# A change to a kernel

A Trainium2 kernel in raw Bass. Each change is traced through the code before it is run; then its result is given, and at the end why.

## The reference

~~~python
import numpy as np
import jax
import jax.numpy as jnp
def _softmax(x, axis=-1):
    return jax.nn.softmax(x, axis=axis)
def _gelu(x):
    return jax.nn.gelu(x, approximate=True)
def _silu(x):
    return jax.nn.silu(x)
def _sigmoid(x):
    return jax.nn.sigmoid(x)
def _layernorm(x, axis=-1, eps=1e-05):
    m = jnp.mean(x, axis=axis, keepdims=True)
    v = jnp.var(x, axis=axis, keepdims=True)
    return (x - m) / jnp.sqrt(v + eps)
def _scatter_add(tgt, idx, src, axis=0):
    return tgt.at[idx].add(src)
def _segment_sum(src, seg, n):
    return jax.ops.segment_sum(src, seg, n)
kernel_name = 'mk_adj_preln_d1_adj_r2_ef0f2d'
def setup_inputs(seed: int=0):
    np.random.seed(seed)
    _w = jnp.asarray
    def _rec_inputs():
        import jax
        import jax.numpy as jnp
        _gk = jax.random.key(seed)
        x = -0.0005207 + 1.001 * jax.random.normal(jax.random.fold_in(_gk, 1), (8192, 128), jnp.float32)
        _w = (1.0 + jnp.arange(8192, dtype=jnp.float32)) ** (-0.5)
        _w = _w / _w.mean()
        _pij = jnp.clip(0.000244141 * _w[:, None] * _w[None, :], 0.0, 1.0)
        _a = jax.random.uniform(jax.random.fold_in(_gk, 2), (8192, 8192)) < _pij
        _a = jnp.logical_or(_a, jnp.eye(8192, dtype=bool))
        _af = _a.astype(jnp.float32)
        _af = _af * jax.random.uniform(jax.random.fold_in(_gk, 3), (8192, 8192), jnp.float32, 0.05, 1)
        adj = _af
        return (x, adj)
    x, adj = _rec_inputs()
    def _L0_gnn_setup():
        import jax, jax.numpy as jnp
        import numpy as np
        ALPHA = 0.1
        N, F = (8192, 128)
        key = jax.random.key(seed)
        k1, k2, k3 = jax.random.split(key, 3)
        x = jax.random.normal(k1, (N, F), dtype=jnp.float32)
        adj = jax.random.uniform(k2, (N, N), dtype=jnp.float32)
        h = jax.random.normal(k3, (N, F), dtype=jnp.float32)
        return {'x': x, 'adj': adj, 'h': h}
    _L0_gnn_all = _L0_gnn_setup()
    _L0_gnn_in = {k: v for k, v in _L0_gnn_all.items() if k in ('h',)}
    del _L0_gnn_all
    return {'x': x, 'adj': adj, 'L0_gnn_h': _L0_gnn_in['h']}
def reference(x, adj, L0_gnn_h):
    import jax
    import jax.numpy as jnp
    def _L0_gnn_ref(x, adj, h):
        import jax, jax.numpy as jnp
        import numpy as np
        ALPHA = 0.1
        N, F = (8192, 128)
        return (1.0 - ALPHA) * (adj @ x) + ALPHA * h
    h = jnp.maximum(_layernorm(x, axis=-1), 0.0)
    x = x + _L0_gnn_ref(h, adj, L0_gnn_h)
    return x
_drawn_inputs = setup_inputs
def setup_inputs(seed=0):
    import zlib
    import numpy as np
    out = dict(_drawn_inputs(seed))
    spreads = {}
    factors = {}
    for name, (base, spread) in spreads.items():
        noise = np.random.default_rng([zlib.crc32(name.encode()), seed]).standard_normal(out[name].shape)
        drawn = base * np.exp(spread * noise) if base else spread * noise
        out[name] = jnp.asarray(drawn.astype(out[name].dtype))
    for name, factor in factors.items():
        out[name] = (out[name] * factor).astype(out[name].dtype)
    return out
~~~

## The kernel

This version passes the check below. Lines that stand in the diff are not repeated here, as marked.

~~~python
from contextlib import ExitStack
import concourse.bass as bass
from concourse import mybir
F32 = mybir.dt.float32
F32R = mybir.dt.float32r
ALU = mybir.AluOpType
ACT = mybir.ActivationFunctionType
ALPHA = 0.1
EPS = 1e-05
P = 128
BM = 512
TILES_U = 4
SPLIT = (3, 3)
TILES_G = TILES_U * len(SPLIT)
SPLIT_G = sum(SPLIT)
FIRST = 10
RING = 8
# ... lines 18 to 23 stand in the diff
    GROUPS, F = x_t.shape[0], x_t.shape[1]
    BLOCKS, UNITS = adj_t.shape[0], adj_t.shape[1]
    KT = GROUPS * TILES_G
    BT = BM // P
    LAPS = UNITS // RING
# ... lines 29 to 38 stand in the diff
        def sb(name, shape, dt=F32):
            return ctx.enter_context(nc.sbuf_tensor(name, shape, dt))
        def sem(name):
            return ctx.enter_context(nc.semaphore(name))
        x_sb = sb("x_sb", [P, X_RING * TILES_G, P])
        plain_h = sb("plain_h", [P, KT - N_ALL, F])
        h1_sb = sb("h1_sb", [P, N_ALL, F], F32R)
        h2_sb = sb("h2_sb", [P, N_ALL, F], F32R)
        e_sb = sb("e_sb", [P, N_ALL, F], F32R)
        adj_sb = sb("adj_sb", [P, RING, TILES_U, BM])
        early_h = sb("early_h", [P, EARLY * SPLIT_G, F])
        a1_sb = sb("a1_sb", [P, SLOTS, N_SPLIT, BM], F32R)
        a2_sb = sb("a2_sb", [P, SLOTS, N_SPLIT, BM], F32R)
        d_sb = sb("d_sb", [P, SLOTS, N_SPLIT, BM], F32R)
        base_sb = sb("base_sb", [P, BM])
        xrow_sb = sb("xrow_sb", [P, BM])
        out_sb = sb("out_sb", [P, BM])
# ... lines 56 to 62 stand in the diff
        within = sb("within", [P, TILES_G])
        var = sb("var", [P, TILES_G])
        std = sb("std", [P, TILES_G])
# ... lines 66 to 80 stand in the diff
        identity_ready = sem("identity_ready")
# ... lines 82 to 87 stand in the diff
        scale_ready = sem("scale_ready")
        h_ready = sem("h_ready")
# ... lines 90 to 105 stand in the diff
        @block.sync
        def _(sp):
            def load_x(g):
                if g >= X_RING:
                    sp.wait_ge(rows_ready, (g - X_RING + 1) * (TILES_G // BT))
                at = g % X_RING * TILES_G
                sp.dma_start(x_sb[:, at:at + TILES_G, :], x_t[g]).then_inc(x_loaded[g], 16)
            def load_unit(i, u):
                sp.dma_start(adj_sb[:, u % RING, :, :], adj_t[i, u]).then_inc(adj_loaded[u % RING], 16)
            def load_base(i, group, half):
                sp.dma_start(base_sb[:, :], h_t[i]).then_inc(base_loaded, 16)
                sp.dma_start(xrow_sb[:, :], x_t[group, :, half * BM:(half + 1) * BM]).then_inc(base_loaded, 16)
# ... lines 118 to 134 stand in the diff
                load_unit(i, u)
                if u == RING + 4:
# ... lines 137 to 152 stand in the diff
        def _(pool):
            nc.gpsimd.memset(identity[:, :], 0.0).then_inc(cleared, 1)
            pool.wait_ge(cleared, 1)
            nc.gpsimd.affine_select(out=identity[:, :], in_=identity[:, :], compare_op=ALU.not_equal, fill=1.0,
                                    base=0, pattern=[[-1, P]], channel_multiplier=1).then_inc(identity_ready, 1)
            for g in range(GROUPS):
                pool.wait_ge(e_ready, g + 1)
                part = e_sb[:, g * SPLIT_G:(g + 1) * SPLIT_G, :]
# ... lines 161 to 430 stand in the diff
    from concourse.bass_utils import run_bass_kernel_spmd
    x, adj, h = (np.asarray(a) for a in (x, adj, L0_gnn_h))
    N, F = x.shape
    blocks, units = N // BM, N // (P * TILES_U)
    def transposed(a, rows):
        return np.ascontiguousarray(a.reshape(-1, rows, F).transpose(0, 2, 1))
    arrays = {
        "adj_t": np.ascontiguousarray(adj.reshape(blocks, BM, units, TILES_U, P).transpose(0, 2, 4, 3, 1)),
        "x_t": transposed(x, TILES_G * P),
        "h_t": transposed(h, BM),
    }
    nc = bacc.Bacc("TRN2", target_bir_lowering=False, num_devices=1,
                   dynamic_dma_scratch_size=1024)
    args = [nc.dram_tensor(name, a.shape, F32, kind="ExternalInput").ap() for name, a in arrays.items()]
    out = nc.dram_tensor("out_t", (blocks, F, BM), F32, kind="ExternalOutput").ap()
    gnn_layer(nc, *args, out)
    r = run_bass_kernel_spmd(nc, [arrays], core_ids=[0])
    return np.ascontiguousarray(r.results[0]["out_t"].transpose(0, 2, 1).reshape(N, F))
~~~

## The check

Each version is built for the chip and then run in the instruction-level simulator with its race detector on. The run must end, and the outputs must be finite and agree with the reference within bounds. A version can fail by a data race, a semaphore race, a deadlock, NaN or inf, wrong values, a read of memory that it has not written, or a refusal by the build. The simulator fills memory that was never written with NaN and refuses most reads of bytes that still belong to an earlier tile.

## Change 1, to the kernel above

~~~diff
--- before.py
+++ after.py
@@ -18,6 +18,7 @@
 EARLY = 4
 X_RING = 4
 SLOTS = 2
+ROWS = 3
 HALF = 4096.0
 BELOW = 1.0 - 2.0 ** -13
 def gnn_layer(nc, adj_t, x_t, h_t, out_t):
@@ -29,10 +30,8 @@
     N_SPLIT = SPLIT[0]
     N_ALL = UNITS * N_SPLIT
     assert F == P and UNITS * TILES_U == KT and BLOCKS * BT == KT and UNITS % RING == 0 and UNITS % len(SPLIT) == 0
-    assert SPLIT[0] == SPLIT[1] == TILES_U - 1 and N_SPLIT == 3
-    assert FIRST % SLOTS == 0 and BLOCKS % 2 == 0 and TILES_G * P == 2 * BM
-    def block_of(pair, odd):
-        return pair * 2 + (1 if odd else 2)
+    assert SPLIT[0] == SPLIT[1] == TILES_U - 1 and N_SPLIT == 3 and TILES_G == 2 * BT
+    assert FIRST % SLOTS == 0 and BLOCKS % 2 == 0 and TILES_G * P == 2 * BM and FIRST >= GROUPS
     def split_units(i, u):
         return i * UNITS + (u - FIRST)
     with ExitStack() as ctx:
@@ -56,7 +55,7 @@
         identity = sb("identity", [P, P])
         stats = sb("stats", [P, TILES_G, 6])
         mean2 = sb("mean2", [P, TILES_G])
-        shift = sb("shift", [P, TILES_G])
+        shift = sb("shift", [P, 2, TILES_G])
         gap = sb("gap", [P, TILES_G])
         gap2 = sb("gap2", [P, TILES_G])
         spread = sb("spread", [P, TILES_G])
@@ -66,15 +65,15 @@
         rough = sb("rough", [P, TILES_G])
         square = sb("square", [P, TILES_G])
         error = sb("error", [P, TILES_G])
-        rstd = sb("rstd", [P, TILES_G])
-        large = ctx.enter_context(nc.psum_tensor("large", [P, 2, BM], F32))
+        rstd = sb("rstd", [P, 2, TILES_G])
+        large = ctx.enter_context(nc.psum_tensor("large", [P, BM], F32))
         small = ctx.enter_context(nc.psum_tensor("small", [P, BM], F32))
-        lead = ctx.enter_context(nc.psum_tensor("lead", [P, 5, BM], F32R))
+        lead = ctx.enter_context(nc.psum_tensor("lead", [P, SLOTS * N_SPLIT, BM], F32R))
         def rows(g, k):
-            return lead[:, bass.ds(g % 2 * 2 + k // BT, 1), k % BT * F:(k % BT + 1) * F].bitcast(F32)
+            return lead[:, g % ROWS * 2 + k // BT, k % BT * F:(k % BT + 1) * F].bitcast(F32)
         begin_loaded = sem("begin_loaded")
+        begin_adj = sem("begin_adj")
         x_loaded = [sem(f"x_loaded{g}") for g in range(GROUPS)]
-        end_loaded = sem("end_loaded")
         adj_loaded = [sem(f"adj_loaded{j}") for j in range(RING)]
         rows_ready = sem("rows_ready")
         cleared = sem("cleared")
@@ -82,6 +81,7 @@
         base_loaded = sem("base_loaded")
         unit_used = sem("unit_used")
         ln_step = sem("ln_step")
+        stats_ready = sem("stats_ready")
         var_ready = sem("var_ready")
         std_ready = sem("std_ready")
         rstd_ready = sem("rstd_ready")
@@ -90,16 +90,16 @@
         h1_ready = sem("h1_ready")
         e_ready = sem("e_ready")
         h_split = sem("h_split")
+        lead_ready = sem("lead_ready")
         a1_ready = sem("a1_ready")
         a1_used = sem("a1_used")
-        lead01_ready = sem("lead01_ready")
-        lead2_ready = sem("lead2_ready")
         a2_dve = sem("a2_dve")
         a2_pool = sem("a2_pool")
         d_ready = sem("d_ready")
-        end_small_ready = sem("end_small_ready")
-        small_taken = sem("small_taken")
+        d_used = sem("d_used")
+        base_scaled = sem("base_scaled")
         base_summed = sem("base_summed")
+        large_taken = sem("large_taken")
         out_ready = sem("out_ready")
         stored = sem("stored")
         block = ctx.enter_context(nc.Block())
@@ -118,17 +118,20 @@
             def store(i):
                 sp.wait_ge(out_ready, i)
                 sp.dma_start(out_t[i - 1], out_sb[:, :]).then_inc(stored, 16)
-            x_ahead = {0: [2], 1: [3], 2: [4], 3: [5], 4: [6], 6: [7]}
             half = TILES_G // 2
             sp.dma_start(x_sb[:, 0:half, :], x_t[0, :, 0:half * P]).then_inc(begin_loaded, 16)
             sp.dma_start(x_sb[:, half:TILES_G, :], x_t[0, :, half * P:TILES_G * P]).then_inc(x_loaded[0], 16)
+            half = TILES_U // 2
+            sp.dma_start(adj_sb[:, 0, 0:half, :], adj_t[0, 0, :, 0:half, :]).then_inc(begin_adj, 16)
             load_x(1)
-            for u in range(UNITS):
+            sp.dma_start(adj_sb[:, 0, half:TILES_U, :], adj_t[0, 0, :, half:TILES_U, :]).then_inc(adj_loaded[0], 16)
+            load_x(2)
+            for u in range(1, UNITS):
                 if u >= RING:
                     sp.wait_ge(unit_used, u - RING + 1)
                 load_unit(0, u)
-                for g in x_ahead.get(u, []):
-                    load_x(g)
+                if u + 2 < GROUPS:
+                    load_x(u + 2)
             load_base(0, 0, 0)
             def load_block_unit(i, u, group, half):
                 sp.wait_ge(unit_used, i * UNITS + (u - RING + 1))
@@ -137,16 +140,12 @@
                     store(i)
                     load_base(i, group, half)
             with sp.Fori(0, BLOCKS // 2 - 1) as pair:
-                for odd in (1, 0):
-                    for u in range(UNITS):
-                        load_block_unit(block_of(pair, odd), u, pair if odd else pair + 1, odd)
-            for u in range(UNITS - 1):
+                for u in range(UNITS):
+                    load_block_unit(pair * 2 + 1, u, pair, 1)
+                for u in range(UNITS):
+                    load_block_unit(pair * 2 + 2, u, pair + 1, 0)
+            for u in range(UNITS):
                 load_block_unit(BLOCKS - 1, u, GROUPS - 1, 1)
-            sp.wait_ge(unit_used, BLOCKS * UNITS - RING)
-            half = TILES_U // 2
-            for at, loaded in ((0, adj_loaded[(UNITS - 1) % RING]), (half, end_loaded)):
-                sp.dma_start(adj_sb[:, (UNITS - 1) % RING, at:at + half, :],
-                             adj_t[BLOCKS - 1, UNITS - 1, :, at:at + half, :]).then_inc(loaded, 16)
             store(BLOCKS)
             sp.wait_ge(stored, 16 * (BLOCKS + 1))
         @block.gpsimd
@@ -161,270 +160,282 @@
                 nc.gpsimd.tensor_scalar(part, part.bitcast(F32), HALF, 1.0, ALU.mult, ALU.mult).then_inc(h_split, 1)
             def trailing_parts(i, u):
                 s = u % SLOTS
+                if u == 10:
+                    pool.wait_ge(base_loaded, i * 32 + 32)
                 pool.wait_ge(a1_ready, split_units(i, u) + 1)
                 if not (isinstance(i, int) and i == 0 and u < FIRST + SLOTS):
                     pool.wait_ge(unit_used, i * UNITS + (u - SLOTS + 1))
                 nc.gpsimd.tensor_tensor(a2_sb[:, s, 1:N_SPLIT, :], adj_sb[:, u % RING, 1:N_SPLIT, :],
                                         a1_sb[:, s, 1:N_SPLIT, :].bitcast(F32), ALU.subtract).then_inc(a2_pool, 1)
+            def base(i, u):
+                if u == 10:
+                    nc.gpsimd.tensor_scalar(base_sb[:, :], base_sb[:, :], ALPHA, 1.0,
+                                            ALU.mult, ALU.mult).then_inc(base_scaled, 1)
+                if u == 12:
+                    pool.wait_ge(base_scaled, i + 1)
+                    nc.gpsimd.tensor_tensor(base_sb[:, :], base_sb[:, :], xrow_sb[:, :],
+                                            ALU.add).then_inc(base_summed, 1)
             for u in range(FIRST, UNITS):
                 trailing_parts(0, u)
-            with pool.Fori(1, BLOCKS - 1) as i:
+                base(0, u)
+            with pool.Fori(1, BLOCKS) as i:
                 for u in range(UNITS):
                     trailing_parts(i, u)
-            for u in range(UNITS - 1):
-                trailing_parts(BLOCKS - 1, u)
+                    base(i, u)
         @block.tensor
         def _(pe):
             def turn(g):
                 pe.wait_ge(begin_loaded if g == 0 else x_loaded[g], 16)
-                if g >= 2:
-                    pe.wait_ge(h_ready, (g - 1) * TILES_G)
+                if g >= ROWS:
+                    pe.wait_ge(h_ready, (g - ROWS + 1) * TILES_G)
                 for k in range(TILES_G):
                     if g == 0 and k == TILES_G // 2:
                         pe.wait_ge(x_loaded[0], 16)
                     mm = nc.tensor.transpose(rows(g, k), x_sb[:, g % X_RING * TILES_G + k, :], identity[:, :])
                     if k % BT == BT - 1:
                         mm.then_inc(rows_ready, 1)
-            def stationary(u, k):
-                if k >= N_SPLIT:
-                    return plain_h[:, u * (TILES_U - N_SPLIT) + k - N_SPLIT, :]
-                return early_h[:, u * N_SPLIT % (EARLY * SPLIT_G) + k, :]
+            def early_products(u, k0=0, k1=TILES_U):
+                for k in range(k0, k1):
+                    pe.wait_ge(h_ready, u * TILES_U + k + 1)
+                    if k < N_SPLIT:
+                        tile = early_h[:, u * N_SPLIT % (EARLY * SPLIT_G) + k, :]
+                    else:
+                        tile = plain_h[:, u, :]
+                    mm = nc.tensor.matmul(large[:, :], tile, adj_sb[:, u % RING, k, :],
+                                          start=(u == 0 and k == 0), stop=False)
+                if k1 == TILES_U:
+                    mm.then_inc(unit_used, 1)
+            def plain_product(i, u):
+                pe.wait_ge(adj_loaded[u % RING], i * (16 * LAPS) + 16 * (u // RING + 1))
+                nc.tensor.matmul(large[:, :], plain_h[:, u, :], adj_sb[:, u % RING, N_SPLIT, :],
+                                 start=(u == 0), stop=False)
+            def cross_products(i, u):
+                pe.wait_ge(d_ready, split_units(i, u) + 1)
+                for k in range(N_SPLIT):
+                    mm = nc.tensor.matmul(large[:, :], e_sb[:, u * N_SPLIT + k, :], d_sb[:, u % SLOTS, k, :],
+                                          start=False, stop=(u == UNITS - 1 and k == N_SPLIT - 1))
+                mm.then_inc(d_used, 1)
             def leading_products(i, u, first):
                 pe.wait_ge(a1_ready, split_units(i, u) + 1)
                 for k in range(N_SPLIT):
                     mm = nc.tensor.matmul(small[:, :], h1_sb[:, u * N_SPLIT + k, :], a1_sb[:, u % SLOTS, k, :],
                                           start=(first and k == 0), stop=False)
                 mm.then_inc(a1_used, 1)
-            def trailing_products(i, u, last):
+            def trailing_products(i, u):
                 pe.wait_ge(a2_dve, split_units(i, u) + 1)
                 pe.wait_ge(a2_pool, split_units(i, u) + 1)
                 for k in range(N_SPLIT):
                     mm = nc.tensor.matmul(small[:, :], h2_sb[:, u * N_SPLIT + k, :], a2_sb[:, u % SLOTS, k, :],
-                                          start=False, stop=(last and k == N_SPLIT - 1))
-                return mm
-            def cross_products(i, odd, u, last):
-                pe.wait_ge(d_ready, split_units(i, u) + 1)
-                for k in range(N_SPLIT):
-                    mm = nc.tensor.matmul(large[:, odd, :], e_sb[:, u * N_SPLIT + k, :], d_sb[:, u % SLOTS, k, :],
-                                          start=False, stop=(last and k == N_SPLIT - 1))
-                return mm
-            def plain_products(odd, u, k0, k1=TILES_U):
-                for k in range(k0, k1):
-                    mm = nc.tensor.matmul(large[:, odd, :], stationary(u, k), adj_sb[:, u % RING, k, :],
-                                          start=(u == 0 and k == k0), stop=False)
-                return mm
-            def unit_plain(i, odd, u):
-                pe.wait_ge(adj_loaded[u % RING], i * (16 * LAPS) + 16 * (u // RING + 1))
-                plain_products(odd, u, N_SPLIT)
-            def unit_split(i, odd, u, first, last):
-                leading_products(i, u, first)
-                cross_products(i, odd, u, last)
-                trailing_products(i, u, last).then_inc(unit_used, 1)
-            def begin_block(i, odd):
-                unit_plain(i, odd, 0)
-                unit_plain(i, odd, 1)
-                pe.wait_ge(small_taken, i)
-                unit_split(i, odd, 0, True, False)
-                unit_split(i, odd, 1, False, False)
+                                          start=False, stop=(u == UNITS - 1 and k == N_SPLIT - 1))
+                mm.then_inc(unit_used, 1)
             pe.wait_ge(identity_ready, 1)
             turn(0)
+            pe.wait_ge(begin_adj, 16)
+            early_products(0, 0, TILES_U // 2)
             turn(1)
-            for u in range(UNITS):
-                if 2 <= u + 1 < GROUPS:
-                    turn(u + 1)
-                if u < FIRST:
-                    pe.wait_ge(adj_loaded[u % RING], 16 * (u // RING + 1))
-                    for k in range(TILES_U):
-                        pe.wait_ge(h_ready, u * TILES_U + k + 1)
-                        mm = nc.tensor.matmul(large[:, 0, :], stationary(u, k), adj_sb[:, u % RING, k, :],
-                                              start=(u == 0 and k == 0), stop=False)
-                    mm.then_inc(unit_used, 1)
-                else:
-                    if u % len(SPLIT) == 0:
-                        pe.wait_ge(h_split, u // len(SPLIT) + 1)
-                    unit_plain(0, 0, u)
-                    unit_split(0, 0, u, u == FIRST, u == UNITS - 1)
-            with pe.Fori(0, BLOCKS // 2 - 1) as pair:
-                for odd in (1, 0):
-                    i = block_of(pair, odd)
-                    begin_block(i, odd)
-                    for u in range(2, UNITS):
-                        unit_plain(i, odd, u)
-                        unit_split(i, odd, u, False, u == UNITS - 1)
-                    pe.wait_ge(out_ready, i)
-            i, u = BLOCKS - 1, UNITS - 1
-            begin_block(i, 1)
-            for j in range(2, UNITS - 2):
-                unit_plain(i, 1, j)
-                unit_split(i, 1, j, False, False)
-            unit_plain(i, 1, u - 1)
-            pe.wait_ge(adj_loaded[u % RING], i * (16 * LAPS) + 16 * (u // RING + 1))
-            plain_products(1, u, 0, TILES_U // 2)
-            leading_products(i, u - 1, False)
-            trailing_products(i, u - 1, True).then_inc(end_small_ready, 1)
-            pe.wait_ge(end_loaded, 16)
-            plain_products(1, u, TILES_U // 2).then_inc(unit_used, 1)
-            cross_products(i, 1, u - 1, True).then_inc(unit_used, 1)
+            pe.wait_ge(adj_loaded[0], 16)
+            early_products(0, TILES_U // 2)
+            turn(2)
+            for u in range(1, FIRST):
+                pe.wait_ge(adj_loaded[u % RING], 16 * (u // RING + 1))
+                early_products(u)
+                if u + 2 < GROUPS:
+                    turn(u + 2)
+            for u in range(FIRST, UNITS):
+                if u % len(SPLIT) == 0 or u == FIRST:
+                    pe.wait_ge(h_split, u // len(SPLIT) + 1)
+                plain_product(0, u)
+                cross_products(0, u)
+                leading_products(0, u, u == FIRST)
+                trailing_products(0, u)
+            with pe.Fori(1, BLOCKS) as i:
+                for u in range(UNITS):
+                    if u == 0:
+                        pe.wait_ge(large_taken, i)
+                    plain_product(i, u)
+                    cross_products(i, u)
+                    if u == 0:
+                        pe.wait_ge(out_ready, i)
+                    leading_products(i, u, u == 0)
+                    trailing_products(i, u)
         @block.scalar
         def _(act):
             def deviation(n, k0=0, k1=TILES_G):
                 act.wait_ge(var_ready, n + 1)
                 nc.scalar.activation(std[:, k0:k1], var[:, k0:k1], ACT.Sqrt).then_inc(std_ready, 1)
-            def normalise(g, n, tiles=range(TILES_G)):
-                act.wait_ge(scale_ready, n + 1)
-                for k in tiles:
+            def normalise(g, k0, k1):
+                for k in range(k0, k1):
                     j, t = k // TILES_U, k % TILES_U
                     if t < N_SPLIT:
-                        tile = early_h[:, bass.ds(g % EARLY * SPLIT_G + j * N_SPLIT + t, 1), :]
+                        tile = early_h[:, g % EARLY * SPLIT_G + j * N_SPLIT + t, :]
                     else:
-                        tile = plain_h[:, bass.ds(g * (TILES_G - SPLIT_G) + j, 1), :]
-                    nc.scalar.activation(tile, rows(g, k), ACT.Relu,
-                                         scale=rstd[:, k:k + 1], bias=shift[:, k:k + 1]).then_inc(h_ready, 1)
+                        tile = plain_h[:, g * (TILES_G - SPLIT_G) + j, :]
+                    nc.scalar.activation(tile, rows(g, k), ACT.Relu, scale=rstd[:, g % 2, k:k + 1],
+                                         bias=shift[:, g % 2, k:k + 1]).then_inc(h_ready, 1)
             def leading_h(g):
                 act.wait_ge(h_ready, g * TILES_G + TILES_G)
-                nc.scalar.activation(h1_sb[:, bass.ds(g * SPLIT_G, SPLIT_G), :],
-                                     early_h[:, bass.ds(g % EARLY * SPLIT_G, SPLIT_G), :], ACT.Copy,
+                nc.scalar.activation(h1_sb[:, g * SPLIT_G:(g + 1) * SPLIT_G, :],
+                                     early_h[:, g % EARLY * SPLIT_G:(g % EARLY + 1) * SPLIT_G, :], ACT.Copy,
                                      scale=BELOW / HALF).then_inc(h1_ready, 1)
             deviation(0, 0, BT)
-            normalise(0, 0, range(BT))
+            act.wait_ge(scale_ready, 1)
+            normalise(0, 0, BT)
             deviation(1, BT, TILES_G)
-            normalise(0, 1, range(BT, TILES_G))
-            with act.Fori(1, EARLY) as g:
-                deviation(g + 1)
-                leading_h(g - 1)
-                normalise(g, g + 1)
-            with act.Fori(EARLY, GROUPS) as g:
-                deviation(g + 1)
-                leading_h(g - 1)
-                act.wait_ge(unit_used, (g - EARLY + 1) * len(SPLIT))
-                normalise(g, g + 1)
-            leading_h(GROUPS - 1)
+            act.wait_ge(scale_ready, 2)
+            normalise(0, BT, TILES_G)
+            deviation(2)
+            leading_h(0)
+            for g in range(1, GROUPS):
+                if g >= EARLY:
+                    act.wait_ge(unit_used, (g - EARLY + 1) * len(SPLIT))
+                act.wait_ge(scale_ready, g + 2)
+                normalise(g, 0, TILES_G - 2)
+                if g < GROUPS - 1:
+                    deviation(g + 2)
+                normalise(g, TILES_G - 2, TILES_G)
+                leading_h(g)
             def leading_part(i, u):
                 s, count = u % SLOTS, split_units(i, u) + 1
-                begun = not (isinstance(i, int) and i == 0)
+                reused = not (isinstance(i, int) and i == 0 and u < FIRST + SLOTS)
                 act.wait_ge(adj_loaded[u % RING], i * (16 * LAPS) + 16 * (u // RING + 1))
-                if begun or u >= FIRST + SLOTS:
+                if reused:
+                    act.wait_ge(a2_dve, count - SLOTS)
+                nc.scalar.activation(lead[:, s * N_SPLIT:(s + 1) * N_SPLIT, :], adj_sb[:, u % RING, 0:N_SPLIT, :],
+                                     ACT.Copy, scale=BELOW).then_inc(lead_ready, 1)
+                if reused:
                     act.wait_ge(a1_used, count - SLOTS)
                     act.wait_ge(a2_pool, count - SLOTS)
                 nc.scalar.activation(a1_sb[:, s, :, :], adj_sb[:, u % RING, 0:N_SPLIT, :],
                                      ACT.Copy, scale=BELOW).then_inc(a1_ready, 1)
-                if begun or u >= FIRST + SLOTS:
-                    act.wait_ge(a2_dve, count - SLOTS)
-                nc.scalar.activation(lead[:, s * 2:s * 2 + 2, :], adj_sb[:, u % RING, 0:2, :],
-                                     ACT.Copy, scale=BELOW).then_inc(lead01_ready, 1)
-                if begun or u >= FIRST + 1:
-                    act.wait_ge(d_ready, count - 1)
-                nc.scalar.activation(lead[:, 4:5, :], adj_sb[:, u % RING, 2:3, :],
-                                     ACT.Copy, scale=BELOW).then_inc(lead2_ready, 1)
             for u in range(FIRST, UNITS):
                 leading_part(0, u)
-            with act.Fori(1, BLOCKS - 1) as i:
+            with act.Fori(1, BLOCKS) as i:
                 for u in range(UNITS):
                     leading_part(i, u)
-            for u in range(UNITS - 1):
-                leading_part(BLOCKS - 1, u)
         @block.vector
         def _(dve):
             dve.sem_inc(stored, 16)
-            def normalisation(g, n, k0=0, k1=TILES_G):
-                STEPS = 6
-                for k in range(k0, k1):
-                    if k % BT == 0:
-                        dve.wait_ge(rows_ready, g * (TILES_G // BT) + (k // BT + 1))
-                    last = nc.vector.bn_stats(stats[:, k, :], rows(g, k))
-                last.then_inc(ln_step, 1)
+            STEPS = 5
+            def statistics(g, k):
+                if k % BT == 0:
+                    dve.wait_ge(rows_ready, g * (TILES_G // BT) + (k // BT + 1))
+                done = nc.vector.bn_stats(stats[:, k, :], rows(g, k))
+                if k == TILES_G - 1 or (g == 0 and k == BT - 1):
+                    done.then_inc(stats_ready, 1)
+            def sums(n, k0=0, k1=TILES_G):
+                s = stats[:, k0:k1, :]
+                dve.wait_ge(stats_ready, n + 1)
+                nc.vector.tensor_tensor(gap[:, k0:k1], s[:, :, 1], s[:, :, 4], ALU.subtract)
+                nc.vector.tensor_tensor(spread[:, k0:k1], s[:, :, 2], s[:, :, 5], ALU.add)
+                nc.vector.tensor_tensor(mean2[:, k0:k1], s[:, :, 1], s[:, :, 4], ALU.add).then_inc(ln_step, 1)
+            def variance(n, k0=0, k1=TILES_G):
                 dve.wait_ge(ln_step, n * STEPS + 1)
-                nc.vector.tensor_tensor(gap[:, k0:k1], stats[:, k0:k1, 1], stats[:, k0:k1, 4], ALU.subtract)
-                nc.vector.tensor_tensor(spread[:, k0:k1], stats[:, k0:k1, 2], stats[:, k0:k1, 5], ALU.add)
-                nc.vector.tensor_tensor(mean2[:, k0:k1], stats[:, k0:k1, 1], stats[:, k0:k1, 4],
-                                        ALU.add).then_inc(ln_step, 1)
-                dve.wait_ge(ln_step, n * STEPS + 2)
                 nc.vector.tensor_scalar(within[:, k0:k1], spread[:, k0:k1], 1.0 / F, EPS, ALU.mult, ALU.add)
                 nc.vector.scalar_tensor_tensor(gap2[:, k0:k1], gap[:, k0:k1], 0.25, gap[:, k0:k1],
                                                ALU.mult, ALU.mult).then_inc(ln_step, 1)
-                dve.wait_ge(ln_step, n * STEPS + 3)
+                dve.wait_ge(ln_step, n * STEPS + 2)
                 nc.vector.tensor_tensor(var[:, k0:k1], within[:, k0:k1], gap2[:, k0:k1],
                                         ALU.add).then_inc(var_ready, 1)
+            def inverse(g, n, k0=0, k1=TILES_G):
+                ahead = 1 <= g < GROUPS - 1
                 dve.wait_ge(std_ready, n + 1)
                 nc.vector.reciprocal(rough[:, k0:k1], std[:, k0:k1]).then_inc(ln_step, 1)
-                dve.wait_ge(ln_step, n * STEPS + 4)
+                if ahead:
+                    statistics(g + 1, 0)
+                dve.wait_ge(ln_step, n * STEPS + 3)
                 nc.vector.tensor_tensor(square[:, k0:k1], rough[:, k0:k1], rough[:, k0:k1],
                                         ALU.mult).then_inc(ln_step, 1)
-                dve.wait_ge(ln_step, n * STEPS + 5)
+                if ahead:
+                    statistics(g + 1, 1)
+                dve.wait_ge(ln_step, n * STEPS + 4)
                 nc.vector.scalar_tensor_tensor(error[:, k0:k1], square[:, k0:k1], -0.5, var[:, k0:k1],
                                                ALU.mult, ALU.mult).then_inc(ln_step, 1)
-                dve.wait_ge(ln_step, n * STEPS + 6)
-                if not isinstance(g, int):
-                    dve.wait_ge(h_ready, g * TILES_G)
-                nc.vector.scalar_tensor_tensor(rstd[:, k0:k1], error[:, k0:k1], 1.5, rough[:, k0:k1],
+                if ahead:
+                    statistics(g + 1, 2)
+                dve.wait_ge(ln_step, n * STEPS + 5)
+                if g >= 2:
+                    dve.wait_ge(h_ready, (g - 1) * TILES_G)
+                nc.vector.scalar_tensor_tensor(rstd[:, g % 2, k0:k1], error[:, k0:k1], 1.5, rough[:, k0:k1],
                                                ALU.add, ALU.mult).then_inc(rstd_ready, 1)
+                if ahead:
+                    statistics(g + 1, 3)
                 dve.wait_ge(rstd_ready, n + 1)
-                nc.vector.scalar_tensor_tensor(shift[:, k0:k1], mean2[:, k0:k1], -0.5, rstd[:, k0:k1],
-                                               ALU.mult, ALU.mult).then_inc(scale_ready, 1)
+                nc.vector.scalar_tensor_tensor(shift[:, g % 2, k0:k1], mean2[:, k0:k1], -0.5,
+                                               rstd[:, g % 2, k0:k1], ALU.mult, ALU.mult).then_inc(scale_ready, 1)
+                if ahead:
+                    for k in range(BT, TILES_G):
+                        statistics(g + 1, k)
+            def h_part(g):
+                h1 = h1_sb[:, g * SPLIT_G:(g + 1) * SPLIT_G, :].bitcast(F32)
+                return h1, early_h[:, g % EARLY * SPLIT_G:(g % EARLY + 1) * SPLIT_G, :]
             def trailing_h(g):
                 dve.wait_ge(h1_ready, g + 1)
-                part = bass.ds(g * SPLIT_G, SPLIT_G)
-                h1 = h1_sb[:, part, :].bitcast(F32)
-                h = early_h[:, bass.ds(g % EARLY * SPLIT_G, SPLIT_G), :]
-                nc.vector.scalar_tensor_tensor(h2_sb[:, part, :], h1, -HALF, h, ALU.mult, ALU.add)
-                nc.vector.scalar_tensor_tensor(e_sb[:, part, :], h1, -(HALF + 1.0), h,
+                h1, h = h_part(g)
+                nc.vector.scalar_tensor_tensor(h2_sb[:, g * SPLIT_G:(g + 1) * SPLIT_G, :], h1, -HALF, h,
+                                               ALU.mult, ALU.add)
+            def cross_h(g):
+                h1, h = h_part(g)
+                nc.vector.scalar_tensor_tensor(e_sb[:, g * SPLIT_G:(g + 1) * SPLIT_G, :], h1, -(HALF + 1.0), h,
                                                ALU.mult, ALU.add).then_inc(e_ready, 1)
-            normalisation(0, 0, 0, BT)
-            normalisation(0, 1, BT, TILES_G)
-            with dve.Fori(1, GROUPS) as g:
-                normalisation(g, g + 1)
+            for k in range(BT):
+                statistics(0, k)
+            sums(0, 0, BT)
+            variance(0, 0, BT)
+            statistics(0, BT)
+            inverse(0, 0, 0, BT)
+            for k in range(BT + 1, TILES_G):
+                statistics(0, k)
+            sums(1, BT, TILES_G)
+            variance(1, BT, TILES_G)
+            inverse(0, 1, BT, TILES_G)
+            for k in range(TILES_G):
+                statistics(1, k)
+            sums(2)
+            variance(2)
+            for g in range(1, GROUPS):
+                inverse(g, g + 1)
+                if g < GROUPS - 1:
+                    sums(g + 2)
                 trailing_h(g - 1)
+                if g < GROUPS - 1:
+                    variance(g + 2)
+                cross_h(g - 1)
             trailing_h(GROUPS - 1)
-            def base(i):
-                dve.wait_ge(base_loaded, i * 32 + 32)
-                nc.vector.scalar_tensor_tensor(base_sb[:, :], base_sb[:, :], ALPHA, xrow_sb[:, :],
-                                               ALU.mult, ALU.add).then_inc(base_summed, 1)
-            def add_small(i, at_end=False):
+            cross_h(GROUPS - 1)
+            def add_large(i):
                 dve.wait_ge(base_summed, i)
-                if at_end:
-                    dve.wait_ge(end_small_ready, 1)
-                else:
-                    dve.wait_ge(unit_used, i * UNITS)
-                nc.vector.scalar_tensor_tensor(base_sb[:, :], small[:, :], (1.0 - ALPHA) * (HALF + 1.0), base_sb[:, :],
-                                               ALU.mult, ALU.add).then_inc(small_taken, 1)
-            def add_large(i, bank):
-                dve.wait_ge(small_taken, i)
+                dve.wait_ge(d_used, split_units(i, 0))
+                nc.vector.scalar_tensor_tensor(base_sb[:, :], large[:, :], 1.0 - ALPHA, base_sb[:, :],
+                                               ALU.mult, ALU.add).then_inc(large_taken, 1)
+            def add_small(i):
+                dve.wait_ge(large_taken, i)
                 dve.wait_ge(unit_used, i * UNITS)
                 dve.wait_ge(stored, i * 16)
-                nc.vector.scalar_tensor_tensor(out_sb[:, :], large[:, bank, :], 1.0 - ALPHA, base_sb[:, :],
+                nc.vector.scalar_tensor_tensor(out_sb[:, :], small[:, :], (1.0 - ALPHA) * (HALF + 1.0), base_sb[:, :],
                                                ALU.mult, ALU.add).then_inc(out_ready, 1)
             def trailing_parts(i, u):
                 s, count = u % SLOTS, split_units(i, u) + 1
-                dve.wait_ge(lead01_ready, count)
-                if not (isinstance(i, int) and i == 0 and u < FIRST + SLOTS):
+                reused = not (isinstance(i, int) and i == 0 and u < FIRST + SLOTS)
+                a, a1 = adj_sb[:, u % RING, :, :], lead[:, s * N_SPLIT:(s + 1) * N_SPLIT, :].bitcast(F32)
+                dve.wait_ge(lead_ready, count)
+                if reused:
+                    dve.wait_ge(d_used, count - SLOTS)
+                nc.vector.scalar_tensor_tensor(d_sb[:, s, :, :], a1, 1.0 + 1.0 / HALF, a[:, 0:N_SPLIT, :],
+                                               ALU.mult, ALU.subtract).then_inc(d_ready, 1)
+                if reused:
                     dve.wait_ge(unit_used, i * UNITS + (u - SLOTS + 1))
-                nc.vector.scalar_tensor_tensor(d_sb[:, s, 0:2, :], lead[:, s * 2:s * 2 + 2, :].bitcast(F32),
-                                               1.0 + 1.0 / HALF, adj_sb[:, u % RING, 0:2, :],
-                                               ALU.mult, ALU.subtract)
-                nc.vector.tensor_tensor(a2_sb[:, s, 0:1, :], adj_sb[:, u % RING, 0:1, :],
-                                        lead[:, s * 2:s * 2 + 1, :].bitcast(F32), ALU.subtract).then_inc(a2_dve, 1)
-                dve.wait_ge(lead2_ready, count)
-                nc.vector.scalar_tensor_tensor(d_sb[:, s, 2:3, :], lead[:, 4:5, :].bitcast(F32),
-                                               1.0 + 1.0 / HALF, adj_sb[:, u % RING, 2:3, :],
-                                               ALU.mult, ALU.subtract).then_inc(d_ready, 1)
-            def block_parts(i, odd, units):
-                for u in range(units):
+                nc.vector.tensor_tensor(a2_sb[:, s, 0:1, :], a[:, 0:1, :], a1[:, 0:1, :],
+                                        ALU.subtract).then_inc(a2_dve, 1)
+            for u in range(FIRST, UNITS):
+                trailing_parts(0, u)
+            with dve.Fori(1, BLOCKS) as i:
+                for u in range(UNITS):
                     trailing_parts(i, u)
                     if u == 0:
+                        add_large(i)
                         add_small(i)
-                    if u == 2:
-                        add_large(i, 1 - odd)
-                    if u == 12:
-                        base(i)
-            for u in range(FIRST, UNITS):
-                trailing_parts(0, u)
-            base(0)
-            with dve.Fori(0, BLOCKS // 2 - 1) as pair:
-                for odd in (1, 0):
-                    block_parts(block_of(pair, odd), odd, UNITS)
-            block_parts(BLOCKS - 1, 1, UNITS - 1)
-            add_small(BLOCKS, at_end=True)
-            add_large(BLOCKS, 1)
+            add_large(BLOCKS)
+            add_small(BLOCKS)
 def kernel(x, adj, L0_gnn_h):
     import numpy as np
     import concourse.bacc as bacc
~~~

### Trace

1. The diff in order.
- ROWS = 3 is added, the asserts change and block_of goes. rstd and shift become [P, 2, TILES_G].
- large becomes one bank, lead becomes six, and rows(g, k) takes bank g % 3 * 2 + k // BT.
- Semaphores in: begin_adj, stats_ready, lead_ready, d_used, base_scaled, large_taken. Out: end_loaded, lead01_ready, lead2_ready, end_small_ready, small_taken.
- SP: unit 0 is split in two, x loads are re-timed, and the special end is dropped.
- Pool: it takes the base computation.
- PE: order is plain, cross, leading, trailing, with one large bank.
- ACT: the group loop is unrolled, deviation moves inside normalise, and one lead copy comes before a1.
- DVE: the normalisation is pipelined, d comes before a2, and add_large comes before add_small.

2. Sizes. KT = 64, UNITS = 16, BLOCKS = 16, GROUPS = 8, LAPS = 2. The new asserts hold: 8 = 2·4 and 10 ≥ 8. PSUM is 1 + 1 + 6 = 8 banks, as 2 + 1 + 5 was. SBUF grows by 64 bytes per partition.

3. SP start. adj_loaded[0] receives 16 only from the second half of unit 0, and begin_adj receives 16 from the first. PE waits on begin_adj for k = 0, 1 and on adj_loaded[0] ≥ 16 for k = 2, 3. Unit 8 brings the slot to 32 = 16·(8//8+1), so later counts agree. load_x(u + 2) for u = 1..5 gives g = 3..7, each once. load_x(7) waits for rows_ready 8, which is turn(3). That turn follows early_products(1), whose adj load is already issued.

4. Do the transposed rows collide with readers? Groups 0..7 sit in bank pairs 01, 23, 45, 01, 23, 45, 01, 23. turn(3) waits for h_ready 8, and turn(7) for 40, which is groups 0..4; group 4 used the same pair. DVE statistics of the old group precede its scale_ready, which ACT awaits before those h tiles. While ACT reads g, DVE may read g+1 and PE may write g+2, all in different pairs. Within a group, rows_ready counts per bank, so DVE reads bank 0 while PE writes bank 1. No bank conflict appears.

5. The ln_step arithmetic, STEPS = 5: sums gives 1, gap2 gives 2, and rough, square and error give 3, 4 and 5. The waits are n·5+1, +2, +3, +4, +5, matching. stats_ready reaches 1 at (0,3), 2 at (0,7) and 3 at (1,7); sums(n) waits for n+1. Inside inverse(1), all eight statistics(2, ·) are issued, giving 4 for sums(3). inverse(6) makes group 7's, and inverse(7) is not ahead. Nothing is missing.

6. Can stats, var or std be overwritten early? statistics(g+1) follows sums(g+1), which read group g, on the same FIFO engine, with ln_step waits in between. variance(g+2) writes var after ln_step ≥ (g+2)·5+2, so error of the previous n has finished reading it. ACT writes std for that n only after var_ready, hence after rough read the old one. Each read of a result has a wait on an increment at or after its producer.

7. rstd and shift slot g % 2: inverse(2) waits for h_ready 8, so group 0's tiles are done; inverse(7) waits for 48, groups 0..5. Group 0's two halves share slot 0 but disjoint columns.

8. Is there a cycle in the prologue? ACT at g waits scale_ready g+2. DVE inside inverse(g) needs turn(g+1), which follows early_products(g−1), needing h_ready 4g; ACT has already produced 8g. deviation(g+2), placed before the last two tiles of g, needs variance(g+2). That comes after trailing_h(g−1), needing h1_ready g, given by the earlier leading_h(g−1). At g = 7 ACT waits for unit_used 8, so early_products(7), needing h_ready 32 of an available 56. For group 0: turn(1) needs h_ready 2, and four tiles are produced by normalise(0, 0, 4) without it. No cycle.

9. early_h reuse: normalise(4) overwrites group 0's slot. PE readers are covered by unit_used 2. DVE readers trailing_h(0) and cross_h(0) precede inverse(4), whose scale_ready ACT awaits.

10. lead handover. Unit 10 writes banks 0..2 and unit 11 banks 3..5, which held groups 5, 6, 7. ACT itself read those last, and leading_h(7) waited for h_ready 64; DVE's reads were before scale_ready 9. For unit 12, count = 3 and the wait is a2_dve 1. That increment sits on DVE's last read of the slot, after d. The separate slots keep ACT's write and DVE's read in different banks.

11. Split buffers. a1_sb is released by a1_used and a2_pool; DVE does not read it. d_sb is released by d_used count−2. a2_sb is released by unit_used: for u = 12, the value 11 means unit 10 is finished. The adj slot is released by unit_used from trailing_products, behind waits on d_ready, a1_ready, a2_dve and a2_pool. So all four readers are covered.

12. Block boundary with a single large bank. In block 1, PE waits for large_taken 1 before plain_product's start=True. DVE reaches add_large(1) after trailing_parts(1, 0), which needs unit_used 15 and d_used 5, both from block 0. add_large waits for d_used split_units(1,0) = 6, the number of split units in block 0. It also waits for base_summed 1. small is restarted only after out_ready 1, and add_small waits for unit_used 16, already reachable since PE finishes unit 15 first. At the end d_used = 6 + 15·16 = 246 = split_units(16, 0), and unit_used = 256. Dropping small_taken leaves no reader unordered.

13. Base on Pool. Block 0: the wait at u = 10 wants base_loaded 32. SP issues it after unit 15, which needs unit_used 8, all from early products. Block i: base_loaded i·32+32 is issued at SP's u = 12, needing unit_used i·16+5 and out_ready i. Both come before Pool's u = 10 is needed. The DMA overwrites base_sb after out_ready i, so add_small(i) has read it and Pool has read xrow. The scaling and the sum are separated by base_scaled i+1. The operands are all SBUF, so Pool may use them. The scaled value is ALPHA·h + x, as before.

14. SP in the block loop: pair 0 gives block 1 with (0, half 1) and block 2 with (1, half 0); the last block uses (7, 1). The stored wait i·16 includes the initial 16, and the final wait 272 = 16·17 agrees with sixteen stores.

15. Arithmetic. With e scaled by HALF, 4097(h1·a1 + h2·a2) + e·d reduces to h·a; the scales in add_large and add_small match this. h_split is awaited at u = 10 (6), 12 (7) and 14 (8), so h1, h2 and e exist. Each DVE instruction has at most one PSUM tensor input, and lead is written as a 4-byte type, which the Trainium skill's PSUM page requires.

16. Weighing: no open fault remains. The riskiest access is the restart of the only large bank by plain_product(i, 0), closed by `pe.wait_ge(large_taken, i)` together with `dve.wait_ge(d_used, split_units(i, 0))`. Remaining doubt lies in builder checks on the six-bank lead. The forecast is a pass.

Verdict before the run: it passes the check (chance of passing: 87 in 100).

### Result

The version passed the check. It also gave the right result on a Trainium2 chip.

## Why change 1 passed

A near version failed with a data race:

~~~text
RaceCondition: Single-core race (core 0)
READ(adj_sb) without proper synchronization with prior op WRITE(adj_sb) that updates adj_loaded0 to 32, but this READ only waited on adj_loaded0 >= 16. The prior op is SDMA packets on HWDGE queue of SP (qSPDynamicHW) engines 0,1,2,3,4,5,6,7,8,9,10,11,12,13,14,15 (#18 on engine 0).
Prior Instruction I-75 :  SP DMACopy wait:S[unit_used]>=1 out=[dt.float32@adj_sb_set:[[16384, 128], [1, 2048]]] in=[dt.float32@adj_t_set+2097152:[[2048, 128], [1, 2048]]] queue=qSPDynamicHW mode=Copy oob_is_err=True cce_op=AluOpType.bypass single_packet=False ant_dge_precooked=True  update:S[adj_loaded0]+=16
[cut]
~~~

From that version to this one:

~~~diff
--- before.py
+++ after.py
@@ -161,4 +161,6 @@
             def trailing_parts(i, u):
                 s = u % SLOTS
+                if u == 10:
+                    pool.wait_ge(base_loaded, i * 32 + 32)
                 pool.wait_ge(a1_ready, split_units(i, u) + 1)
                 if not (isinstance(i, int) and i == 0 and u < FIRST + SLOTS):
@@ -168,5 +170,4 @@
             def base(i, u):
                 if u == 10:
-                    pool.wait_ge(base_loaded, i * 32 + 32)
                     nc.gpsimd.tensor_scalar(base_sb[:, :], base_sb[:, :], ALPHA, 1.0,
                                             ALU.mult, ALU.mult).then_inc(base_scaled, 1)
@@ -237,5 +238,5 @@
             turn(2)
             for u in range(1, FIRST):
-                pe.wait_ge(adj_loaded[u % RING], 16)
+                pe.wait_ge(adj_loaded[u % RING], 16 * (u // RING + 1))
                 early_products(u)
                 if u + 2 < GROUPS:
~~~

The tightest place is the second lap of the adj ring in PE's early units. UNITS is 16 and RING is 8, so unit 8 reuses slot 0. For that slot SP raises `adj_loaded[0]` to 16 with the second half of unit 0, and to 32 with unit 8. This version waits for `16 * (u // RING + 1)`, which is 16 for units 1 to 7 and 32 for units 8 and 9.

The near version waited for a plain 16. At unit 8 that was already true, so `early_products(8)` could read `adj_sb` slot 0 while the transfer was still writing it. The message names this: the DMA that "updates adj_loaded0 to 32" reads from offset 2097152 = 8 · 128 · 2048, which is unit 8, and the READ "only waited on adj_loaded0 >= 16". The part of the message printed here does not identify the reading instruction; it is likely PE's unit 8 matmul.

The deciding rule comes from the message and the code. The Trainium skill's DMA page agrees: data has landed only after the transfer's full increment, here the second 16.

What the near version would do on a chip was not run; stale or half-loaded tiles are likely. The remaining orders hold too, among them the restart of the one `large` bank behind `large_taken`.

The trace in hindsight. The forecast was right. Step 3 decided it: "Unit 8 brings the slot to 32 = 16·(8//8+1)" is the very count the near version lacked. 

Step 16 named the restart of `large` as riskiest; that restart is sound, but the near version broke at the adj wait instead. Recounts agree: `d_used` ends at 6 + 240 = 246, the final `stored` wait is 16 · 17 = 272, and `turn(7)` waits for 40.

The result settles the doubt about builder checks on the six-bank `lead`: the build accepts it, and the chip run gave the right result.

To carry over. When a change rewrites waits on a DMA ring in an unrolled loop, run the first unit of the second lap by hand and check that the awaited count includes that lap's own full increment.
